# Modulated random-feature attention layer followed by a top-1 routed expert layer

A Trainium2 kernel in raw Bass, and a series of changes to it. Each change is traced through the code, then its result is given.

Sixteen batches of 512 rows pass through normalisation, random-feature attention, a residual and a top-1 gate, with each compute engine running its own pipelined `batch` steps, partly unrolled and partly in a `Fori`. GpSimd scatters the routed rows into per-expert lists in DRAM, and the vector engine builds a table of blocks from the expert counts, a first part from 13 batches and a second part at the end. The expert phase then runs 72 blocks of 128 rows in turns of eight: the sync engine loads a block into `xin`, PE and the scalar engine apply the two expert matrices with a Gelu between, the vector engine finishes the row and GpSimd stores it. The eight PSUM banks are shared under several names, bank `I` serving the gate, the ranks, the counts and the table. Semaphores with running counts are all that orders the engines.

## The inputs

The reference program's inputs, by name, type and shape:

~~~text
L0_attn_x: float32 [16, 512, 128]
L0_attn_Wq: float32 [128, 128]
L0_attn_bq: float32 [128]
L0_attn_Wk: float32 [128, 128]
L0_attn_bk: float32 [128]
L0_attn_Wv: float32 [128, 128]
L0_attn_bv: float32 [128]
L0_attn_Wo: float32 [128, 128]
L0_attn_bo: float32 [128]
L0_attn_orf: float32 [32, 8]
L0_ffn_gate_W: float32 [128, 8]
L0_ffn_gate_b: float32 [8]
L0_ffn_W1: float32 [8, 128, 512]
L0_ffn_b1: float32 [8, 512]
L0_ffn_W2: float32 [8, 512, 128]
L0_ffn_b2: float32 [8, 128]
L0_c: float32 [16, 128]
L0_wmod: float32 [128, 768]
~~~

## The kernel

This version passes the check below. Parts that the changes do not touch are left out, as marked.

~~~python
from contextlib import ExitStack
import numpy as np
import concourse.bass as bass
from concourse import mybir
F32 = mybir.dt.float32
BF16 = mybir.dt.bfloat16
I32 = mybir.dt.int32
ACT = mybir.ActivationFunctionType
ALU = mybir.AluOpType
AX = mybir.AxisListType
B, L, D = 16, 512, 128
NH, DH, M = 16, 8, 32
E, DFF = 8, 512
P = 128
LT = L // P
NT = B * LT
NC = NH * M // P
CW = D // NC
FC = DFF // P
NBLK = NT + E
U = 8
R4 = 4
KNOWN = B - 3
EARLY = (KNOWN * L - E * (P - 1) + P - 1) // P // U * U
PITCH = NT * P + P
PADROW = E * PITCH
H2, X2, GT, ID, PW = 0, D, 2 * D, 3 * D, 3 * D + 8
NOROW = 1 << 20
FEPS = 1e-6
LNEPS = 1e-5
GMIN = 0.25
WB2, WB1 = DFF, DFF + D
WB = WB1 + FC
KP = P + 2
ROWS = 4
GA, SB, CB, GB = range(ROWS)
W_KA, W_KB, W_QA, W_QB, W_V, W_O = (i * P for i in range(6))
W_ORF = 6 * P
W_GATE = W_ORF + 2 * P
W_BIAS = W_GATE + CW
W_CT = W_BIAS + 4
W_END = W_CT + B
C_ID, C_MASK, C_TRI, C_NORM = 0, P, 2 * P, 3 * P
C_PREF = C_NORM + 2 * P
C_LIST = C_PREF + E
C_NUM = C_LIST + E
C_PAD = C_NUM + LT
C_P = C_PAD + 1
C_END = C_P + 1
R_BV, R_BO, R_GB = 0, D, 2 * D
R_END = R_GB + E
class Batch:
    def __init__(self, i, r):
        self.i, self.r = i, r
        self.v, self.half, self.par = 2 * i + r, i + r // 2, r % 2
    def __add__(self, n):
        return Batch(self.i, self.r + n)
def over_batches(eng, batch):
    batch(Batch(0, 0), first=True)
    batch(Batch(0, 1), second=True)
    batch(Batch(0, 2))
    with eng.Fori(1, B // 2 - 2) as i:
        batch(Batch(i, 1))
        batch(Batch(i, 2))
    batch(Batch(B // 2 - 2, 1))
    batch(Batch(B // 2 - 2, 2), ahead=False)
    batch(Batch(B // 2 - 1, 1), ahead=False, last=True)
class Steps:
    def __init__(self, eng, sem, base):
        self.eng, self.sem, self.base, self.n = eng, sem, base, 0
    def mark(self, instruction):
        instruction.then_inc(self.sem, 1)
        self.n += 1
    def wait(self):
        self.eng.wait_ge(self.sem, self.base + self.n)
def build(nc, x, weights, consts, rows, wmod, firsts, w2, out):
    lists = nc.dram_tensor("experts_lists", [PADROW + P, PW], F32).ap()
    mods = nc.dram_tensor("modulation_rows", [B, ROWS * D], F32).ap()
    with ExitStack() as ctx:
        def sb(name, shape, dt=F32):
            return ctx.enter_context(nc.sbuf_tensor(name, shape, dt))
        def pb(name):
            return ctx.enter_context(nc.psum_tensor(name, [P, 512], F32))
        def sem(name):
            return ctx.enter_context(nc.semaphore(name))
# ... lines 86 to 157 left out
        F = [pb("ps_feat0"), pb("ps_feat1")]
        KV, G = pb("ps_kv"), pb("ps_den")
        H, I = pb("ps_out"), pb("ps_gate")
        PJ = [pb("ps_proj0"), pb("ps_proj1")]
        HID = [F[0], F[1], KV, G]
        XT = H
        Y = PJ
# ... lines 165 to 247 left out
        block = ctx.enter_context(nc.Block())
        def apart(eng):
            eng.wait_ge(s_w, 16)
        def snapped(eng, value):
            return value if isinstance(value, int) else eng.snap(value)
        @block.sync
        def _(sp):
# ... lines 255 to 263 left out
            sp.dma_start(rsb[:], rows).then_inc(s_r, 16)
            sp.wait_ge(s_modr, 1)
            sp.dma_start(mods, modrow[:, :, :].rearrange("b r d -> b (r d)")).then_inc(s_mrow, 16)
            sp.wait_ge(s_mrow, 16)
# ... lines 268 to 270 left out
            with sp.Fori(1, B // 2) as i:
                for parity in range(2):
                    sp.wait_ge(s_x[parity], 16 * i)
                    load_x(2 * i + parity, parity)
            sp.dma_start(firsts_sb[:], firsts).then_inc(s_w1, 16)
            sp.dma_start(w2sb[:, :].rearrange("p (e c d) -> p e c d", e=E, c=FC),
                         w2.rearrange("e (c p) d -> p e c d", p=P)).then_inc(s_w2, 16)
            sp.wait_ge(s_pset, 5)
            sp.dma_start(lists[PADROW:PADROW + P, :], padding[:]).then_inc(s_pad, 16)
            def load_block(k, u):
                row = sp.value_load(blk_row[0:1, bass.ds(k, 1)], min_val=0, max_val=PADROW)
                sp.dma_start(xin[u][:], lists[bass.ds(row, P), :]).then_inc(s_xin[u], 16)
            def load_turns(start, stop):
                with sp.Fori(start, stop) as i:
                    for u in range(U):
                        sp.wait_ge(s_yb, i * U + (u + 1))
                        load_block(i * U + (U + u), u)
            for n in range(2):
                sp.wait_ge(s_scat[n], 16 * LT * ((KNOWN + 1 - n) // 2))
            sp.wait_ge(s_blk, 1)
            for u in range(U):
                load_block(u, u)
            load_turns(0, EARLY // U - 1)
            sp.wait_ge(s_cnti, 1)
            for e in range(E):
                count = sp.value_load(cnt_i[0:1, e:e + 1], min_val=0, max_val=NT * P)
                sp.dma_start(lists[bass.ds(count + e * PITCH, P), :], padding[:]).then_inc(s_pad, 16)
            for n in range(2):
                sp.wait_ge(s_scat[n], 16 * LT * B // 2)
            sp.wait_ge(s_pad, 16 * (E + 1))
            sp.wait_ge(s_blk, 2)
            load_turns(EARLY // U - 1, NBLK // U - 1)
        @block.gpsimd
        def _(pool):
            g_ = nc.gpsimd
            g_.memset(mhalf[:], -0.5).then_inc(s_pset, 1)
            g_.memset(padding[:], 0.0).then_inc(s_pset, 1)
            for n in range(2):
                g_.memset(pay[n][:, :, ID:PW], 0.0).then_inc(s_pset, 1)
            def rstd(b, which):
                ve, out_, ready, done = ((ve1, rstd1, s_var1, s_rstd1), (ve2, rstd2, s_var2, s_rstd2))[which]
                pool.wait_ge(ready, b.v + 1)
                g_.tensor_tensor(out_[:], ve[:], mhalf[:], ALU.pow).then_inc(done, 1)
            def gated(b, first=False):
                ga = modb[:, bass.ds(b.v, 1), GA, :]
                if not first:
                    apart(pool)
                    pool.wait_ge(s_xb, b.v)
                g_.tensor_tensor(bog[:], rsb[:, R_BO:R_BO + D], ga.squeeze(1), ALU.mult).then_inc(s_bog, 1)
                apart(pool)
                pool.wait_ge(s_bog, b.v + 1)
                pool.wait_ge(s_xn1, b.v + 1)
                xt = xall[:, bass.ds(b.v * LT, LT), :]
                g_.tensor_tensor(xt, xt, bog[:, :].unsqueeze(1).to_broadcast([P, LT, D]), ALU.add)\
                    .then_inc(s_xb, 1)
                if not first:
                    apart(pool)
                    pool.wait_ge(s_op, b.v)
                g_.tensor_tensor(wo[:], wsb[:, W_O:W_O + D], ga.squeeze(1), ALU.mult).then_inc(s_wo, 1)
            def experts_input(b):
                h2 = pay[b.par][:, :, H2:H2 + D]
                apart(pool)
                pool.wait_ge(s_xn2, b.v + 1)
                g_.tensor_tensor(h2, xn2[:], modb[:, bass.ds(b.v, 1), CB, :].to_broadcast([P, LT, D]), ALU.mult)\
                    .then_inc(s_h2m, 1)
                apart(pool)
                pool.wait_ge(s_h2m, b.v + 1)
                g_.tensor_tensor(h2, h2, modb[:, bass.ds(b.v, 1), SB, :].to_broadcast([P, LT, D]), ALU.add)\
                    .then_inc(s_h2, 1)
            def scatter(b, tiles=range(LT)):
                value = snapped(pool, b.v + 1)
                apart(pool)
                pool.wait_ge(s_slot, value)
                pool.wait_ge(s_gb, value)
                for t in tiles:
                    g_.indirect_dma_start(out=lists, in_=pay[b.par][:, t, :], in_offset=None,
                                          out_offset=bass.IndirectOffsetOnAxis(ap=slot[b.par][:, t:t + 1], axis=0))\
                        .then_inc(s_scat[b.par], 16)
            def batch(b, first=False, second=False, last=False, ahead=True):
                if first:
                    pool.wait_ge(s_r, 16)
                    pool.wait_ge(s_mb, 16)
                gated(b, first)
                if not first:
                    rstd(b + -1, 1)
                    experts_input(b + -1)
                if not first and not second:
                    scatter(b + -2)
                if ahead:
                    rstd(b + 2, 0)
            rstd(Batch(0, 0), 0)
            rstd(Batch(0, 1), 0)
            over_batches(pool, batch)
            end = Batch(0, B)
            scatter(end + -2)
            rows_out = out.rearrange("b l d -> (b l) d")
            last_row = pool.to_reg(B * L - 1)
            def store(k, u):
                value = pool.to_reg(k + 1)
                apart(pool)
                pool.wait_ge(s_yb, value)
                g_.indirect_dma_start(out=rows_out, in_=yb[u][:], in_offset=None,
                                      out_offset=bass.IndirectOffsetOnAxis(ap=ids[u][:, 0:1], axis=0),
                                      bounds_check=last_row, oob_is_err=False).then_inc(s_yout[u], 16)
            between = {1: lambda: rstd(end + -1, 1), 3: lambda: experts_input(end + -1)}
            for t in range(LT):
                between[U - 1 + t] = lambda t=t: scatter(end + -1, [t])
            for k in range(2 * U):
                store(k, k % U)
                if k in between:
                    between[k]()
            with pool.Fori(2, NBLK // U) as i:
                for u in range(U):
                    store(i * U + u, u)
            for u in range(U):
                pool.wait_ge(s_yout[u], 16 * NBLK // U)
        @block.scalar
        def _(act):
            a = nc.scalar
            act.wait_ge(s_w, 16)
            a.activation(silu[:, 0, :], wsb[:, W_CT:W_CT + B], ACT.Exp, scale=-1.0).then_inc(s_silue, 1)
            def squares(b, i):
                act.wait_ge(s_proj, 5 * b.v + i + 1)
                a.activation(stack[i][64:128, :], PJ[i % 2][64:128, :], ACT.Square,
                             bias=wsb[64:128, W_BIAS + i:W_BIAS + i + 1]).then_inc(s_sq, 1)
            def values(b, i):
                a.activation(stack[i][0:64, :], PJ[i % 2][0:64, :], ACT.Identity,
                             bias=wsb[0:64, W_BIAS + i:W_BIAS + i + 1]).then_inc(s_qv, 1)
            def feature(b, j):
                act.wait_ge(s_feat, 2 * NC * b.v + j + 1)
                src = F[j % 2][:, :]
                if j < LT:
                    dst, src = kf[:, j, :, 0:P], src.rearrange("p (c m) -> p c m", c=NC)
                else:
                    dst = qf[:, j - LT, :]
                a.activation(dst, src, ACT.Exp).then_inc(s_exp, 1)
            def h2T_copy(b):
                act.wait_ge(s_h2t, b.v + 1)
                a.activation(h2T[:], I[:], ACT.Copy).then_inc(s_h2T, 1)
            def gate_rows(b):
                if not (isinstance(b.half, int) and b.half == 0):
                    value = snapped(act, 16 * LT * b.half)
                    apart(act)
                    act.wait_ge(s_scat[b.par], value)
                a.activation(pay[b.par][:, :, GT:GT + D],
                             modb[:, bass.ds(b.v, 1), GB, :].to_broadcast([P, LT, D]), ACT.Copy).then_inc(s_gb, 1)
            def batch(b, first=False, second=False, last=False, ahead=True):
                for j in range(2 * NC):
                    feature(b, j)
                if not last:
                    squares(b + 1, 0)
                act.wait_ge(s_kvt, b.v + 1)
                a.activation(kvm[:], G[:, 0:2 * P], ACT.Copy).then_inc(s_kvm, 1)
                if not last:
                    squares(b + 1, 1)
                if not first:
                    h2T_copy(b + -1)
                act.wait_ge(s_den, b.v + 1)
                act.wait_ge(s_eps, b.v + 1)
                a.activation(den[:], G[:], ACT.Identity, bias=kveps[:, 1:2]).then_inc(s_denp, 1)
                if not last:
                    for n in (2, 3):
                        squares(b + 1, n)
                        values(b + 1, n)
                if first:
                    act.wait_ge(s_mb, 16)
                if not first:
                    gate_rows(b + -1)
# ... lines 439 to 444 left out
            def copy_xT(k, u):
                act.wait_ge(s_bt, k + 1)
                a.activation(xT[u % 2][:], XT[:, 0:P], ACT.Copy).then_inc(s_bT, 1)
            def turn(i, last=False, between={}):
                for u in range(U):
                    if not (last and u == U - 1):
                        copy_xT(i * U + (u + 1), u + 1)
                    act.wait_ge(s_hid, i * U + (u + 1))
                    for c in range(FC):
                        ins = a.activation(g[u % R4][:, c * P:(c + 1) * P], HID[u % R4][:, c * P:(c + 1) * P],
                                           ACT.Gelu, bias=firsts_c[u % R4][:, WB1 + c:WB1 + c + 1])
                    ins.then_inc(s_gelu, 1)
                    for step in between.get(u, []):
                        step()
            copy_xT(0, 0)
            turn(0, between={6: [lambda: h2T_copy(end + -1), lambda: gate_rows(end + -1)]})
            with act.Fori(1, NBLK // U - 1) as i:
                turn(i)
            turn(NBLK // U - 1, last=True)
        @block.vector
        def _(dve):
            v = nc.vector
            v.memset(ones32[:], 1.0).then_inc(s_set, 1)
            v.memset(kf[:, :, :, P:KP], FEPS).then_inc(s_set, 1)
            v.memset(ones_bf[:], 1.0).then_inc(s_set, 1)
            v.memset(seen[:], 0.0).then_inc(s_set, 1)
            dve.wait_ge(s_silue, 1)
            v.tensor_scalar(silu[:, 1, :], silu[:, 0, :], 1.0, None, ALU.add).then_inc(s_set, 1)
            dve.wait_ge(s_set, 5)
            v.reciprocal(silu[:, 2, :], silu[:, 1, :]).then_inc(s_set, 1)
# ... lines 475 to 480 left out
            v.scalar_tensor_tensor(out=feat_w[:], in0=wsb[:, W_ORF:W_ORF + 2 * P], scalar=float(DH ** -0.25),
                                   in1=csb[:, C_NORM:C_NORM + 2 * P], op0=ALU.mult, op1=ALU.add).then_inc(s_fw, 1)
            v.tensor_copy(tri[:], csb[:, C_TRI:C_TRI + P]).then_inc(s_fw, 1)
            dve.wait_ge(s_modp, 1)
            v.tensor_copy(sa[:], F[0][:, 0:B])
            v.tensor_scalar(ca1[:], F[0][:, B:2 * B], 1.0, None, ALU.add).then_inc(s_cols, 1)
            v.tensor_copy(modrow[:, SB, :], I[0:B, 0:D])
            v.tensor_scalar(modrow[:, CB, :], I[0:B, D:2 * D], 1.0, None, ALU.add)
# ... lines 489 to 492 left out
            dve.wait_ge(s_set, 7)
            v.tensor_scalar(gsign[:, :, :], gsign[:, :, :], -1.0, None, ALU.add).then_inc(s_set, 1)
            dve.wait_ge(s_set, 8)
            for n, row, gate in gates:
# ... lines 497 to 499 left out
            for n, row, gate in gates:
                ins = v.scalar_tensor_tensor(out=modrow[:, row, :], in0=modrow[:, row, :], scalar=GMIN,
                                             in1=gsign[:, n, :], op0=ALU.max, op1=ALU.mult)
            ins.then_inc(s_modr, 1)
            def stats(b, which):
                st, mv, ve, step, ready = ((st1, mv1, ve1, s_ln1, s_var1), (st2, mv2, ve2, s_ln2, s_var2))[which]
# ... lines 506 to 517 left out
                v.scalar_tensor_tensor(out=ve[:], in0=mv[:, :, 2], scalar=0.25, in1=mv[:, :, 1],
                                       op0=ALU.mult, op1=ALU.add).then_inc(ready, 1)
            def ln_row(b, which, t):
                if which:
                    return pay[b.par][:, t, X2:X2 + D]
                return xall[:, bass.ds(b.v * LT + t, 1), :].squeeze(1)
            def first_stats(b):
                value = snapped(dve, 16 * (b.half + 1))
                apart(dve)
                dve.wait_ge(s_x[b.par], value)
                stats(b, 0)
            def normalise(b, which, first=False):
                mv, rstd, xn, rdy, done = ((mv1, rstd1, xn1, s_rstd1, s_xn1), (mv2, rstd2, xn2, s_rstd2, s_xn2))[which]
                dve.wait_ge(rdy, b.v + 1)
                if not first:
                    dve.wait_ge(s_h2m if which else s_t1, b.v)
                for t in range(LT):
                    ins = v.tensor_scalar(xn[:, t, :], ln_row(b, which, t), mv[:, t, 0:1], rstd[:, t:t + 1],
                                          ALU.subtract, ALU.mult)
                ins.then_inc(done, 1)
            def modulate(b):
                dve.wait_ge(s_t1, b.v + 1)
                v.tensor_scalar(hT[:], H[:], ca1[:, bass.ds(b.v, 1)], sa[:, bass.ds(b.v, 1)], ALU.mult, ALU.add)\
                    .then_inc(s_hT, 1)
            def values(b, i):
                dve.wait_ge(s_proj, 5 * b.v + i + 1)
                v.tensor_scalar(stack[i][0:64, :], PJ[i % 2][0:64, :], wsb[0:64, W_BIAS + i:W_BIAS + i + 1], None,
                                ALU.add).then_inc(s_kval, 1)
            def v_values(b):
                dve.wait_ge(s_proj, 5 * b.v + 5)
                v.tensor_tensor(v_sb[:], PJ[0][:, :].rearrange("p (t d) -> p t d", t=LT),
                                rsb[:, R_BV:R_BV + D].unsqueeze(1).to_broadcast([P, LT, D]), ALU.add).then_inc(s_v, 1)
            def kv_values(b, first=False):
                dve.wait_ge(s_kv, b.v + 1)
                if not first:
                    dve.wait_ge(s_denp, b.v)
                v.scalar_tensor_tensor(out=kvT[:, 0:P], in0=KV[:, 0:P], scalar=KV[:, P:P + 1], in1=mask,
                                       op0=ALU.add, op1=ALU.mult, accum_out=kvsum[:, 0:1])
                v.scalar_tensor_tensor(out=kvT[:, P:2 * P], in0=KV[:, 256:256 + P], scalar=float(L * FEPS), in1=mask,
                                       op0=ALU.add, op1=ALU.mult, accum_out=kvsum[:, 1:2]).then_inc(s_kvT, 1)
                dve.wait_ge(s_kvT, b.v + 1)
                v.tensor_scalar(kveps[:], kvsum[:], FEPS, None, ALU.mult).then_inc(s_eps, 1)
            def attention(b):
# ... lines 561 to 564 left out
                v.scalar_tensor_tensor(out=oT[:], in0=KV[:], scalar=kveps[:, 0:1], in1=rden[:],
                                       op0=ALU.add, op1=ALU.mult).then_inc(s_oT, 1)
            def residual(b, bank=H):
                dve.wait_ge(s_op, b.v + 1)
                dve.wait_ge(s_xb, b.v + 1)
                if not (isinstance(b.half, int) and b.half == 0):
                    dve.wait_ge(s_scat[b.par], 16 * LT * b.half)
                v.tensor_tensor(pay[b.par][:, :, X2:X2 + D], bank[:, :].rearrange("p (t d) -> p t d", t=LT),
                                xall[:, bass.ds(b.v * LT, LT), :], ALU.add).then_inc(s_x2, 1)
            def second_stats(b):
                value = snapped(dve, b.v + 1)
                apart(dve)
                dve.wait_ge(s_x2, value)
                stats(b, 1)
            def gateT(b):
                dve.wait_ge(s_lg, b.v + 1)
                v.tensor_copy(lgT[:], I[:, 0:P]).then_inc(s_lgT, 1)
            def experts(b):
                s = Steps(dve, s_rt, 8 * b.v)
                tb = lambda r: r.unsqueeze(1).to_broadcast([P, LT, E])
                eb = lambda r: r.unsqueeze(2).to_broadcast([P, LT, E])
                dve.wait_ge(s_lgt, b.v + 1)
                s.mark(v.tensor_tensor(lg[:], I[:, P:2 * P].rearrange("p (t c) -> p t c", t=LT)[:, :, 0:E],
                                       tb(rsb[:, R_GB:R_GB + E]), ALU.add))
                s.wait()
                s.mark(v.tensor_reduce(out=top[:], in_=lg[:], op=ALU.max, axis=AX.X))
                s.wait()
                s.mark(v.tensor_tensor(eq[:], lg[:], eb(top[:, :]), ALU.is_ge))
                s.wait()
                s.mark(v.tensor_tensor(eq[:], eq[:], tb(csb[:, C_PREF:C_PREF + E]), ALU.mult))
                s.wait()
                s.mark(v.tensor_reduce(out=top[:], in_=eq[:], op=ALU.max, axis=AX.X))
                s.wait()
                v.tensor_tensor(oh[:], eq[:], eb(top[:, :]), ALU.is_equal).then_inc(s_oh, 1)
            def slots(b):
                s = Steps(dve, s_rt, 8 * b.v + 5)
                dve.wait_ge(s_rank, b.v + 1)
                v.tensor_reduce(out=ohsum[:], in_=oh[:, :, :].rearrange("p t e -> p e t"), op=ALU.add, axis=AX.X)
                s.mark(v.tensor_tensor(rk[:], I[:, 2 * P:2 * P + LT * E].rearrange("p (t e) -> p t e", t=LT),
                                       csb[:, C_LIST:C_LIST + E].unsqueeze(1).to_broadcast([P, LT, E]), ALU.add))
                s.wait()
                v.tensor_tensor(seen[:], seen[:], ohsum[:], ALU.add).then_inc(s_seen, 1)
                v.tensor_copy(pay[b.par][:, :, ID:ID + 1].bitcast(I32), num[:, :].unsqueeze(2))
                s.mark(v.tensor_tensor(rk[:], rk[:], oh[:], ALU.mult))
                s.wait()
                v.tensor_scalar(num[:], num[:], float(L), None, ALU.add)
                s.mark(v.tensor_reduce(out=slot_f[:], in_=rk[:], op=ALU.add, axis=AX.X))
                s.wait()
                v.tensor_copy(slot[b.par][:], slot_f[:]).then_inc(s_slot, 1)
            def table(part):
                s = Steps(dve, s_end, steps[0])
                counts = I[:, 2 * P + LT * E:2 * P + LT * E + E]
                dve.wait_ge(s_cnt, part + 1)
                if part == 0:
                    dve.wait_ge(s_lgt, KNOWN + 1)
                if part == 0:
                    s.mark(v.tensor_copy(cnt_b[:], counts))
                else:
                    v.tensor_copy(cnt_i[:], counts).then_inc(s_cnti, 1)
                    s.mark(v.tensor_scalar(nblk[:], counts, float(P - 1), None, ALU.add))
                    s.wait()
                    s.mark(v.tensor_copy(cnt_b[:], nblk[:]))
                s.wait()
                s.mark(v.tensor_scalar(cnt_b[:], cnt_b[:], P.bit_length() - 1, None, ALU.arith_shift_right))
                s.wait()
                s.mark(v.tensor_copy(nblk[:], cnt_b[:]))
                s.wait()
                if part == 0:
                    s.mark(v.memset(done[:], 0.0))
                    s.wait()
                s.mark(v.tensor_tensor(nblk[:], nblk[:], done[:, 0:E], ALU.subtract))
                s.wait()
                v.scalar_tensor_tensor(out=jump[:], in0=nblk[:], scalar=-1.0, in1=done[:, 1:E + 1],
                                       op0=ALU.mult, op1=ALU.add)
                s.mark(v.tensor_tensor_scan(out=endblk[:], data0=ones32[:, 0:E], data1=nblk[:], initial=0.0,
                                            op0=ALU.mult, op1=ALU.add))
                s.wait()
                s.mark(v.tensor_tensor(jump[:], jump[:], done[:, 0:E], ALU.subtract))
                s.wait()
                s.mark(v.tensor_scalar(jump[:], jump[:], float(PITCH // P), None, ALU.add))
                s.wait()
                number = csb[:, C_P:C_P + 1]
                v.scalar_tensor_tensor(out=tmp[:, 0, :], in0=endblk[:], scalar=number, in1=ones32[:, 0:E],
                                       op0=ALU.is_le, op1=ALU.mult, accum_out=tab[:, 0:1])
                s.mark(v.scalar_tensor_tensor(out=tmp[:, 1, :], in0=endblk[:], scalar=number, in1=jump[:],
                                              op0=ALU.is_le, op1=ALU.mult, accum_out=tab[:, 1:2]))
                s.wait()
                v.tensor_scalar(tab[:, 0:1], tab[:, 0:1], float(E - 1), None, ALU.min)
                s.mark(v.tensor_scalar(tab[:, 1:2], tab[:, 1:2], number, done[:, 0:1], ALU.add, ALU.add))
                s.wait()
                v.tensor_scalar(tab[:, 1:2], tab[:, 1:2], float(P), float(PADROW), ALU.mult, ALU.min)\
                    .then_inc(s_tab, 1)
                if part == 0:
                    s.mark(v.tensor_scalar(endblk[:], endblk[:], float(EARLY), None, ALU.min))
                    dve.wait_ge(s_tab, 1)
                    s.wait()
                    v.tensor_copy(done[:, 0:1], endblk[:, 0:1])
                    s.mark(v.tensor_tensor(done[:, 1:E], endblk[:, 1:E], endblk[:, 0:E - 1], ALU.subtract))
                    s.wait()
                steps[0] += s.n
            def table_rows(part):
                at, n = (0, EARLY) if part == 0 else (EARLY, NBLK - EARLY)
                dve.wait_ge(s_tabT, part + 1)
                v.tensor_copy(blk_e[0:1, at:at + n], I[0:1, 0:n])
                v.tensor_copy(blk_row[0:1, at:at + n], I[0:1, P:P + n]).then_inc(s_blk, 1)
                dve.wait_ge(s_blk, part + 1)
            steps = [0]
            def batch(b, first=False, second=False, last=False, ahead=True):
                v_values(b)
                if not last:
                    normalise(b + 1, 0)
                if last:
                    table(0)
                if not first and not second:
                    experts(b + -2)
                if not first:
                    residual(b + -1)
                if not first:
                    second_stats(b + -1)
                if not last:
                    modulate(b + 1)
                if not first:
                    normalise(b + -1, 1, first=second)
                kv_values(b, first)
                if last:
                    table_rows(0)
                if not first and not second:
                    slots(b + -2)
                if not last:
                    values(b + 1, 0)
                    values(b + 1, 1)
                if ahead:
                    first_stats(b + 2)
                attention(b)
                if not first:
                    gateT(b + -1)
            start, end = Batch(0, 0), Batch(0, B)
            first_stats(start)
            normalise(start, 0, first=True)
            dve.wait_ge(s_cols, 1)
            first_stats(start + 1)
            modulate(start)
            values(start, 0)
            values(start, 1)
            dve.wait_ge(s_r, 16)
            over_batches(dve, batch)
            dve.wait_ge(s_w1, 16)
            def expert_of(k):
                return dve.value_load(blk_e[0:1, bass.ds(k, 1)], min_val=0, max_val=E - 1)
            def copy_firsts(i, u):
                k = i * U + u
                e = expert_of(k)
                if not (isinstance(k, int) and k < R4):
                    apart(dve)
                    dve.wait_ge(s_yst, 2 * k - (2 * R4 - 1))
                v.tensor_copy(firsts_c[u % R4][:], firsts_sb[:, bass.ds(e * WB, WB)]).then_inc(s_fc, 1)
            def result(i, u):
                k = i * U + u
                y, token = yb[u % U], ids[u % U]
                dve.wait_ge(s_y, k + 1)
                if not (isinstance(k, int) and k < U):
                    dve.wait_ge(s_yout[u % U], 16 * (i + u // U))
                v.tensor_tensor(y[:], Y[u % 2][:, 0:D], firsts_c[u % R4][:, WB2:WB2 + D], ALU.add).then_inc(s_yst, 1)
                v.tensor_copy(token[:], xin[u % U][:, ID:ID + 1].bitcast(I32))
                dve.wait_ge(s_yst, 2 * k + 1)
                v.tensor_tensor(y[:], y[:], xin[u % U][:, GT:GT + D], ALU.mult).then_inc(s_yst, 1)
                dve.wait_ge(s_yst, 2 * k + 2)
                v.tensor_tensor(y[:], y[:], xin[u % U][:, X2:X2 + D], ALU.add).then_inc(s_yb, 1)
            def turn(i, first=False, last=False, between={}):
                for u in range(U):
                    if not (first and u < 2):
                        result(i, u - 2)
                    if not (last and u >= U - 2):
                        copy_firsts(i, u + 2)
                    for step in between.get(u, []):
                        step()
            copy_firsts(0, 0)
            copy_firsts(0, 1)
            turn(0, first=True, between={
                0: [lambda: experts(end + -2)],
# ... lines 745 to 760 left out
        def _(pe):
# ... lines 762 to 776 left out
            def project(b, i, first=False):
                if i == 0:
                    pe.wait_ge(s_hT, b.v + 1)
                    if not first:
                        pe.wait_ge(s_v, b.v)
                elif i == 1 and not first:
                    pe.wait_ge(s_qv, 2 * b.v)
                elif i in (2, 3):
                    pe.wait_ge(s_kval, 2 * b.v + i - 1)
                    pe.wait_ge(s_sq, 4 * b.v + i - 1)
                elif i == 4:
                    pe.wait_ge(s_qv, 2 * b.v + 1)
                if i < 4:
                    mm(PJ[i % 2][:, :], wsb[:, i * P:(i + 1) * P], hT[:], start=True, stop=True).then_inc(s_proj, 1)
                else:
                    for t in range(LT):
                        ins = mm(PJ[0][:, t * P:(t + 1) * P], hT[:, t * P:(t + 1) * P], wsb[:, W_V:W_V + D],
                                 start=True, stop=True)
                    ins.then_inc(s_proj, 1)
            def feature(b, j, first=False):
                if not (first and j < 2):
                    pe.wait_ge(s_exp, 2 * NC * b.v + j - 1)
                if j == 0:
                    pe.wait_ge(s_kval, 2 * b.v + 2)
                    pe.wait_ge(s_sq, 4 * b.v + 2)
                if j == LT:
                    pe.wait_ge(s_qv, 2 * b.v + 2)
                ps = F[j % 2]
                if j < LT:
                    for half in range(2):
                        ins = mm(ps[:, half * 2 * P:(half + 1) * 2 * P], stack[half][:, j * P:(j + 1) * P],
                                 feat_w[:], start=True, stop=True)
                else:
                    c = j - LT
                    ins = mm(ps[:, :], feat_w[:, (c % 2) * P:(c % 2 + 1) * P], stack[2 + c // 2][:], start=True, stop=True)
                ins.then_inc(s_feat, 1)
            def kv_product(b, first=False):
                pe.wait_ge(s_exp, 2 * NC * b.v + LT)
                pe.wait_ge(s_v, b.v + 1)
                if not first:
                    pe.wait_ge(s_oT, b.v)
                for t in range(LT):
                    for c in range(NC):
                        mm(KV[c * CW:(c + 1) * CW, 0:P + 1], v_sb[:, t, c * CW:(c + 1) * CW], kf[:, t, c, 0:P + 1],
                           start=(t == 0), stop=(t == LT - 1))
                for t in range(LT):
                    for c in range(NC):
                        ins = mm(KV[c * CW:(c + 1) * CW, 256:256 + P], ones32[:], kf[:, t, c, 0:P],
                                 start=(t == 0), stop=(t == LT - 1))
                ins.then_inc(s_kv, 1)
            def kv_transpose(b):
                pe.wait_ge(s_kvT, b.v + 1)
# ... lines 829 to 842 left out
            def out_project(b, last=False, bank=H):
                pe.wait_ge(s_oT, b.v + 1)
                pe.wait_ge(s_wo, b.v + 1)
                if last:
                    pe.wait_ge(s_slot, B - 1)
                else:
                    pe.wait_ge(s_hT, b.v + 2)
                for t in range(LT):
                    ins = mm(bank[:, t * P:(t + 1) * P], oT[:, t * P:(t + 1) * P], wo[:], start=True, stop=True)
                ins.then_inc(s_op, 1)
            def transpose_h2(b, first=False):
                pe.wait_ge(s_h2, b.v + 1)
                if not first:
                    pe.wait_ge(s_slot, b.v)
                for t in range(LT):
                    ins = tr(I[:, t * P:(t + 1) * P], pay[b.par][:, t, H2:H2 + D], ident)
                ins.then_inc(s_h2t, 1)
            def gate(b):
                pe.wait_ge(s_h2T, b.v + 1)
                for t in range(LT):
                    ins = mm(I[t * CW:(t + 1) * CW, 0:P], wsb[:, W_GATE:W_GATE + CW], h2T[:, t * P:(t + 1) * P],
                             start=True, stop=True)
                ins.then_inc(s_lg, 1)
            def gate_transpose(b):
                pe.wait_ge(s_lgT, b.v + 1)
                tr(I[:, P:2 * P], lgT[:], ident).then_inc(s_lgt, 1)
            def rank(b, first=False):
                pe.wait_ge(s_oh, b.v + 1)
                if not first:
                    pe.wait_ge(s_seen, b.v)
                out_ = I[:, 2 * P:2 * P + LT * E].rearrange("p (t e) -> p t e", t=LT)
                mm(out_, tri[:], oh[:], start=True, stop=False)
                for t in range(1, LT):
                    mm(out_[:, t:LT, :], ones_bf[:], oh[:, 0:LT - t, :], start=False, stop=False)
                mm(out_, ones_bf[:], seen[:, :].unsqueeze(1).to_broadcast([P, LT, E]), start=False, stop=True)\
                    .then_inc(s_rank, 1)
            def count(part):
                pe.wait_ge(s_seen, B if part else KNOWN)
                mm(I[:, 2 * P + LT * E:2 * P + LT * E + E], ones_bf[:], seen[:], start=True, stop=True)\
                    .then_inc(s_cnt, 1)
            def table_transpose(part):
                pe.wait_ge(s_tab, part + 1)
                for n in range(2):
                    ins = tr(I[0:1, n * P:(n + 1) * P], tab[:, n:n + 1], ident)
                ins.then_inc(s_tabT, 1)
            def batch(b, first=False, second=False, last=False, ahead=True):
                feature(b, 0, first)
                feature(b, 1, first)
                project(b, 4)
                if last:
                    pe.wait_ge(s_lgT, KNOWN + 1)
                    count(0)
                if not first and not second:
                    gate_transpose(b + -2)
                if not first:
                    out_project(b + -1)
                for j in range(2, LT + 2):
                    feature(b, j)
                if not last:
                    transpose_xn(b + 1, first)
                kv_product(b, first)
                if not first and not second:
                    rank(b + -2, first=isinstance(b.v, int) and b.v == 2)
                if last:
                    table_transpose(0)
                feature(b, LT + 2)
                feature(b, LT + 3)
                if not last:
                    project(b + 1, 0)
                kv_transpose(b)
                if not last:
                    project(b + 1, 1)
                if not first:
                    transpose_h2(b + -1, first=second)
                attend(b)
                if not last:
                    project(b + 1, 2)
                    project(b + 1, 3)
                if not first:
                    gate(b + -1)
            pe.wait_ge(s_modr, 1)
            pe.wait_ge(s_fw, 3)
            pe.wait_ge(s_set, 4)
            start, end = Batch(0, 0), Batch(0, B)
            transpose_xn(start, first=True)
            for i in range(4):
                project(start, i, first=True)
            over_batches(pe, batch)
            pe.wait_ge(s_blk, 1)
            pe.wait_ge(s_w2, 16)
            def transpose_block(k, u, loads):
                pe.wait_ge(s_xin[u % U], 16 * loads)
                tr(XT[:, 0:P], xin[u % U][:, H2:H2 + D], ident).then_inc(s_bt, 1)
            def hidden(k, u):
                pe.wait_ge(s_fc, k + 1)
                pe.wait_ge(s_bT, k + 1)
                for c in range(FC):
                    ins = mm(HID[u % R4][:, c * P:(c + 1) * P], firsts_c[u % R4][:, c * P:(c + 1) * P], xT[u % 2][:],
                             start=True, stop=True)
                ins.then_inc(s_hid, 1)
            def second(k, u, early=False):
                e = pe.value_load(blk_e[0:1, bass.ds(k, 1)], min_val=0, max_val=E - 1)
                pe.wait_ge(s_gelu, k + 1)
                if not early:
                    pe.wait_ge(s_yst, 2 * k - 3)
                for c in range(FC):
                    ins = mm(Y[u % 2][:, 0:D], g[u % R4][:, c * P:(c + 1) * P], w2sb[:, bass.ds(e * DFF + c * D, D)],
                             start=(c == 0), stop=(c == FC - 1))
                ins.then_inc(s_y, 1)
            def turn(i, first=False, last=False, between={}):
                for u in range(U):
                    k = i * U + u
                    if first and u == 2:
                        pe.wait_ge(s_oT, B)
                    hidden(k, u)
                    if not (last and u == U - 1):
                        transpose_block(k + 1, u + 1, i + 1 + (u + 1) // U)
                    if not (first and u < 2):
                        second(k - 2, (u - 2) % U, early=first and u < 4)
                    for step in between.get(u, []):
                        step()
            transpose_block(0, 0, 1)
            turn(0, first=True, between={
                0: [lambda: gate_transpose(end + -2)],
                1: [lambda: rank(end + -2)],
                2: [lambda: out_project(end + -1, last=True, bank=I)],
                6: [lambda: transpose_h2(end + -1)],
                7: [lambda: gate(end + -1)]})
            turn(1, between={
                0: [lambda: gate_transpose(end + -1)],
                1: [lambda: rank(end + -1)],
                2: [lambda: count(1)],
                4: [lambda: table_transpose(1)]})
            pe.wait_ge(s_blk, 2)
            with pe.Fori(2, NBLK // U - 1) as i:
                turn(i)
            turn(NBLK // U - 1, last=True)
            for u in range(2):
                second(NBLK - 2 + u, U - 2 + u)
def program(nc, ins, outs):
    build(nc, *ins, *outs)
_OUT = (B, L, D)
def _constants():
    c = np.zeros((P, C_END), np.float32)
    p = np.arange(P)
# ... lines 988 to 999 left out
def kernel(L0_attn_x, L0_attn_Wq, L0_attn_bq, L0_attn_Wk, L0_attn_bk, L0_attn_Wv, L0_attn_bv, L0_attn_Wo,
# ... lines 1001 to 1032 left out
    aps = [nc.dram_tensor(n, v.shape, mybir.dt.from_np(v.dtype), kind="ExternalInput").ap()
           for n, v in arrays.items()]
    out = nc.dram_tensor("out", _OUT, F32, kind="ExternalOutput").ap()
# ... lines 1036 to 1039 left out
~~~

## The check

Each version is built for the chip and then run in the instruction-level simulator with its race detector on. The run must end, and the outputs must be finite and agree with the reference within bounds. A version can fail by a data race (a PSUM bank conflict among them), a semaphore race, a deadlock, NaN or inf, wrong values, a read of memory that it has not written, or a refusal by the build. The simulator fills memory that was never written with NaN and refuses most reads of bytes that still belong to an earlier tile.

## Change 1, to the kernel above

~~~diff
--- before.py
+++ after.py
@@ -616,8 +616,6 @@
                 counts = I[:, 2 * P + LT * E:2 * P + LT * E + E]
                 dve.wait_ge(s_cnt, part + 1)
                 if part == 0:
-                    dve.wait_ge(s_lgt, KNOWN + 1)
-                if part == 0:
                     s.mark(v.tensor_copy(cnt_b[:], counts))
                 else:
                     v.tensor_copy(cnt_i[:], counts).then_inc(s_cnti, 1)
@@ -889,11 +887,10 @@
                 feature(b, 0, first)
                 feature(b, 1, first)
                 project(b, 4)
-                if last:
-                    pe.wait_ge(s_lgT, KNOWN + 1)
-                    count(0)
                 if not first and not second:
                     gate_transpose(b + -2)
+                if last:
+                    count(0)
                 if not first:
                     out_project(b + -1)
                 for j in range(2, LT + 2):
~~~

The change moves `count(0)` behind `gate_transpose(b + -2)` in the last batch, and drops the PE wait on `s_lgT` before it and the `s_lgt` wait in `table(0)`. Two things are to be checked: whether `count(0)` writes bank `I` only after `gateT` has read it, and whether `table(0)` reads `counts` while no matrix write to bank `I` can be under way.

In the last batch `b` is 15, so `gate_transpose(b + -2)` serves batch 13 and opens with `pe.wait_ge(s_lgT, b.v + 1)`, a wait for 14. The 14th increment of `s_lgT` comes from `gateT(13)`, whose `tensor_copy` reads `I[:, 0:P]`. `KNOWN + 1` is also 14, so the same wait still stands ahead of `count(0)` on PE. Its own wait for `s_seen` at 13 adds that `slots(12)` has read its ranks. `count(0)` therefore writes behind these reads.

`table(0)` waits for `s_cnt` at 1. The Trainium skill, "TensorE: Matmul & The Clock Gate", states that matrix instructions start and complete in program order, so this count also shows the transpose finished. After `count(0)`, PE writes `H`, `F` and `KV` until `rank(13)`, which waits for `s_oh` at 14. `experts(13)` raises it and stands behind `table(0)`, where `s.wait()` holds the vector engine until the copy of `counts` has completed. No matrix write to `I` can meet that read.

Verdict: it passes the check.

Result: the version passed the check.

## Change 2, to the kernel above

~~~diff
--- before.py
+++ after.py
@@ -20,6 +20,7 @@
 NBLK = NT + E
 U = 8
 R4 = 4
+DVE_ADDS = 2 * U - 2
 KNOWN = B - 3
 EARLY = (KNOWN * L - E * (P - 1) + P - 1) // P // U * U
 PITCH = NT * P + P
@@ -290,11 +291,12 @@
             sp.wait_ge(s_blk, 1)
             for u in range(U):
                 load_block(u, u)
-            load_turns(0, EARLY // U - 1)
+            load_turns(0, 2)
             sp.wait_ge(s_cnti, 1)
             for e in range(E):
                 count = sp.value_load(cnt_i[0:1, e:e + 1], min_val=0, max_val=NT * P)
                 sp.dma_start(lists[bass.ds(count + e * PITCH, P), :], padding[:]).then_inc(s_pad, 16)
+            load_turns(2, EARLY // U - 1)
             for n in range(2):
                 sp.wait_ge(s_scat[n], 16 * LT * B // 2)
             sp.wait_ge(s_pad, 16 * (E + 1))
@@ -365,6 +367,11 @@
             scatter(end + -2)
             rows_out = out.rearrange("b l d -> (b l) d")
             last_row = pool.to_reg(B * L - 1)
+            def add(k, u):
+                value = pool.to_reg(2 * k + 2)
+                apart(pool)
+                pool.wait_ge(s_yst, value)
+                g_.tensor_tensor(yb[u][:], yb[u][:], xin[u][:, X2:X2 + D], ALU.add).then_inc(s_yb, 1)
             def store(k, u):
                 value = pool.to_reg(k + 1)
                 apart(pool)
@@ -374,13 +381,16 @@
                                       bounds_check=last_row, oob_is_err=False).then_inc(s_yout[u], 16)
             between = {1: lambda: rstd(end + -1, 1), 3: lambda: experts_input(end + -1)}
             for t in range(LT):
-                between[U - 1 + t] = lambda t=t: scatter(end + -1, [t])
+                between[U + t] = lambda t=t: scatter(end + -1, [t])
             for k in range(2 * U):
+                if k >= DVE_ADDS:
+                    add(k, k % U)
                 store(k, k % U)
                 if k in between:
                     between[k]()
             with pool.Fori(2, NBLK // U) as i:
                 for u in range(U):
+                    add(i * U + u, u)
                     store(i * U + u, u)
             for u in range(U):
                 pool.wait_ge(s_yout[u], 16 * NBLK // U)
@@ -457,7 +467,7 @@
                     for step in between.get(u, []):
                         step()
             copy_xT(0, 0)
-            turn(0, between={6: [lambda: h2T_copy(end + -1), lambda: gate_rows(end + -1)]})
+            turn(0, between={7: [lambda: h2T_copy(end + -1), lambda: gate_rows(end + -1)]})
             with act.Fori(1, NBLK // U - 1) as i:
                 turn(i)
             turn(NBLK // U - 1, last=True)
@@ -728,8 +738,9 @@
                 v.tensor_copy(token[:], xin[u % U][:, ID:ID + 1].bitcast(I32))
                 dve.wait_ge(s_yst, 2 * k + 1)
                 v.tensor_tensor(y[:], y[:], xin[u % U][:, GT:GT + D], ALU.mult).then_inc(s_yst, 1)
-                dve.wait_ge(s_yst, 2 * k + 2)
-                v.tensor_tensor(y[:], y[:], xin[u % U][:, X2:X2 + D], ALU.add).then_inc(s_yb, 1)
+                if isinstance(k, int) and k < 2 * U:
+                    dve.wait_ge(s_yst, 2 * k + 2)
+                    v.tensor_tensor(y[:], y[:], xin[u % U][:, X2:X2 + D], ALU.add).then_inc(s_yb, 1)
             def turn(i, first=False, last=False, between={}):
                 for u in range(U):
                     if not (first and u < 2):
~~~

The change hands later blocks' `X2` addition to a GpSimd `add`, splits the early `load_turns` around the padding stores, and delays the last `scatter`, `h2T_copy` and `gate_rows`. Two things are to be checked: whether `result` and `add` together raise `s_yb` exactly once per block, in order, and whether the moved waits on `s_cnti`, `s_slot` and `s_h2t` form no cycle.

`result` handles k = 8i + u − 2. Turns 0 and 1, called with a Python `i`, give k = 0 to 13, where the guard keeps the vector engine's add: 14 increments of `s_yb`. In a looped turn `k` is no `int`, and an unrolled turn behind the loop has `k` above 15, so from 14 on `result` ends with its second `s_yst` increment. GpSimd adds where `k >= DVE_ADDS`, which is 14, and throughout its loop, 16 to 71. `add(14)` waits for `s_yst` at 30, which `result(14)` raises behind the add of `result(13)`. Each block counts once, in order.

`load_turns(0, 2)` ends with `s_yb` at 16. That needs `second(15)`, behind `pe.wait_ge(s_blk, 2)`, and `table(1)` raises `s_cnti` before `table_rows(1)` raises `s_blk`. The `s_cnti` wait is then already met.

While `scatter(15)` awaits `s_slot`, stores 0 to 8 are issued, enough for every `result` up to 16. `slots(15)` raises `s_slot` before `result(9)`, since `count(1)` awaits its `s_seen` ahead of `second(9)`. `h2T_copy(15)` follows Gelu 7, which needs `hidden(7)` and `transpose_block(8)`; PE issues both, and `transpose_h2(15)`, before `gate(15)` waits for the copy. No cycle closes.

Verdict: it passes the check.

Result: the version passed the check.

## Change 3, on top of change 1

~~~diff
--- before.py
+++ after.py
@@ -671,10 +671,10 @@
                 v_values(b)
                 if not last:
                     normalise(b + 1, 0)
+                if not first and not second:
+                    experts(b + -2)
                 if last:
                     table(0)
-                if not first and not second:
-                    experts(b + -2)
                 if not first:
                     residual(b + -1)
                 if not first:
@@ -887,10 +887,11 @@
                 feature(b, 0, first)
                 feature(b, 1, first)
                 project(b, 4)
+                if last:
+                    pe.wait_ge(s_lgT, KNOWN + 1)
+                    count(0)
                 if not first and not second:
                     gate_transpose(b + -2)
-                if last:
-                    count(0)
                 if not first:
                     out_project(b + -1)
                 for j in range(2, LT + 2):
~~~

The change runs `experts(b + -2)` before `table(0)` in the last batch, and puts `count(0)`, with a wait on `s_lgT`, before `gate_transpose(b + -2)`. Two things are to be checked: whether the read of `counts` in `table(0)` is ordered after the write of `gate_transpose` to bank `I`, and whether that read is ordered before `rank(b + -2)` writes bank `I`.

`experts(13)` opens with `dve.wait_ge(s_lgt, b.v + 1)`, a wait for 14, which `gate_transpose(13)` meets on completing. It now stands before `table(0)` on the vector engine, so the copy of `counts` is issued after the transpose has finished. That read is ordered behind the transpose, and behind `count(0)` through `s_cnt`.

`rank(13)` waits for `s_oh` at 14 and `s_seen` at 13. The 13th `s_seen` comes from `slots(12)`, in batch 14. The 14th `s_oh` comes from the last instruction of `experts(13)`, now issued before `table(0)`. PE's other waits on the vector engine between `gate_transpose(13)` and `rank(13)` are `s_oT` at 15, `s_hT` at 16 and `s_v` at 16, all raised before `experts(13)` starts.

So once `s_oh` rises, the first matmul of `rank` may write columns 256 to 287 of `I` while `v.tensor_copy(cnt_b[:], counts)` reads columns 288 to 295, in the same bank on the same 128 partitions. PE knows only that the `is_equal` step is complete. The copy behind it is unordered against the write: a data race.

Verdict: it fails with a data race.

Result: the version failed with a data race.

~~~text
PsumBankConflict: PSUM bank conflict (core 0): PE WRITE(ps_gate) and the earlier DVE READ(ps_gate) both use PSUM bank 5, partitions 0-31, and nothing orders them: the earlier instruction is DVE instruction #798 and engine PE is only synchronized with DVE instructions through #797. Two engines may not access one 2048-byte PSUM bank within the same 32-partition quadrant at the same time, reads included and whether or not their bytes overlap (here partitions 0-127 on DVE and 0-127 on PE): the bank is one single-ported RAM per partition and the hardware does not arbitrate. On trn2 the NEFF runs to completion and NRT reports TRAINIUM_NC_ERROR_TYPE_PSUM_COLLISION (NRT_EXEC_COMPLETED_WITH_ERR, code 1004), a colliding read can return corrupted data and a colliding Activation or DVE write is mostly dropped; measured for every pairing of a PE write, an Activation read or write and a DVE read or write in one block, clean across quadrants and across banks. Order the two with a semaphore wait, or put them on different banks. (neuron-cc's scheduler fences such pairs, in a pass concourse does not run; Tile serializes the accesses to each PSUM bank.)
[cut]
~~~

## Change 4, to the kernel above

~~~diff
--- before.py
+++ after.py
@@ -20,6 +20,7 @@
 NBLK = NT + E
 U = 8
 R4 = 4
+DVE_ADDS = 2 * U - 2
 KNOWN = B - 3
 EARLY = (KNOWN * L - E * (P - 1) + P - 1) // P // U * U
 PITCH = NT * P + P
@@ -290,7 +291,7 @@
             sp.wait_ge(s_blk, 1)
             for u in range(U):
                 load_block(u, u)
-            load_turns(0, EARLY // U - 1)
+            load_turns(0, 2)
             sp.wait_ge(s_cnti, 1)
             for e in range(E):
                 count = sp.value_load(cnt_i[0:1, e:e + 1], min_val=0, max_val=NT * P)
~~~

The change defines `DVE_ADDS` and ends the first `load_turns` call at turn 2 instead of `EARLY // U - 1`. Two things are to be checked: whether the `load_turns` calls together load every block that `transpose_block` awaits on `s_xin`, and whether `s_cnti` can be reached with only the blocks loaded before the sync engine waits on it.

Straight code loads blocks 0 to 7, and turn i of `load_turns` loads blocks 8i + 8 to 8i + 15. `load_turns(0, 2)` thus brings blocks 8 to 23, while the last call starts at `EARLY // U - 1`, which is 4, with block 40. No line loads blocks 24 to 39. `xin[0]` receives blocks 0, 8 and 16, so `s_xin[0]` stops at 48, but `transpose_block(24)`, in turn 2 at u = 7, awaits 16 × 4 = 64.

`s_cnti` is raised by `table(1)`, after `count(1)` in PE's turn 1. That turn transposes no block beyond 16, so the 24 loaded blocks suffice. The sync engine passes this wait and the padding stores and reaches turn 4, whose first wait is for `s_yb` at 33.

PE stands at `transpose_block(24)`, before `second(21)`, so `s_y` is 21. `result(21)` needs 22, which leaves `s_yb` at 21. PE waits for a load, the sync engine for `s_yb` at 33 from the vector engine, and the vector engine for `s_y` from PE. The circle is closed and the kernel deadlocks.

Verdict: it deadlocks.

Result: the version deadlocked.

~~~text
DeadlockException: Deadlock detected!
simulate(): machine quiescent with 12 timeline(s) still parked — deadlock:
  Core 0: PE waits for SP, SP waits for DVE, DVE waits for PE.
  The program has branches, so an instruction said to be still to come may never run.
  Core 0: PE is stuck at I-5995 (Matmult, kernel.py:936): block_in0 (Sem173) is 48 and must be >= 64. SP I-573 (DMACopy, kernel.py:283) would add 16, but comes 5 instructions after I-6574, where SP is stuck.
  Core 0: SP is stuck at I-6574 (FusedRegOps, just before kernel.py:282): result_ready (Sem187) is 21 and must be >= 33. DVE I-3321 (TensorTensor, kernel.py:733) adds 1 on each pass of its loop, and DVE is stuck in that loop at I-3601; 17 more instructions would add to it.
  Core 0: DVE is stuck at I-3
~~~

## Change 5, on top of change 1

~~~diff
--- before.py
+++ after.py
@@ -666,6 +666,15 @@
                 v.tensor_copy(blk_e[0:1, at:at + n], I[0:1, 0:n])
                 v.tensor_copy(blk_row[0:1, at:at + n], I[0:1, P:P + n]).then_inc(s_blk, 1)
                 dve.wait_ge(s_blk, part + 1)
+            def expert_of(k):
+                return dve.value_load(blk_e[0:1, bass.ds(k, 1)], min_val=0, max_val=E - 1)
+            def copy_firsts(i, u):
+                k = i * U + u
+                e = expert_of(k)
+                if not (isinstance(k, int) and k < R4):
+                    apart(dve)
+                    dve.wait_ge(s_yst, 2 * k - (2 * R4 - 1))
+                v.tensor_copy(firsts_c[u % R4][:], firsts_sb[:, bass.ds(e * WB, WB)]).then_inc(s_fc, 1)
             steps = [0]
             def batch(b, first=False, second=False, last=False, ahead=True):
                 v_values(b)
@@ -681,13 +690,18 @@
                     second_stats(b + -1)
                 if not last:
                     modulate(b + 1)
-                if not first:
+                if not first and not last:
                     normalise(b + -1, 1, first=second)
                 kv_values(b, first)
                 if last:
+                    normalise(b + -1, 1)
                     table_rows(0)
                 if not first and not second:
                     slots(b + -2)
+                if last:
+                    dve.wait_ge(s_w1, 16)
+                    copy_firsts(0, 0)
+                    copy_firsts(0, 1)
                 if not last:
                     values(b + 1, 0)
                     values(b + 1, 1)
@@ -697,25 +711,11 @@
                 if not first:
                     gateT(b + -1)
             start, end = Batch(0, 0), Batch(0, B)
-            first_stats(start)
-            normalise(start, 0, first=True)
-            dve.wait_ge(s_cols, 1)
             first_stats(start + 1)
-            modulate(start)
             values(start, 0)
             values(start, 1)
             dve.wait_ge(s_r, 16)
             over_batches(dve, batch)
-            dve.wait_ge(s_w1, 16)
-            def expert_of(k):
-                return dve.value_load(blk_e[0:1, bass.ds(k, 1)], min_val=0, max_val=E - 1)
-            def copy_firsts(i, u):
-                k = i * U + u
-                e = expert_of(k)
-                if not (isinstance(k, int) and k < R4):
-                    apart(dve)
-                    dve.wait_ge(s_yst, 2 * k - (2 * R4 - 1))
-                v.tensor_copy(firsts_c[u % R4][:], firsts_sb[:, bass.ds(e * WB, WB)]).then_inc(s_fc, 1)
             def result(i, u):
                 k = i * U + u
                 y, token = yb[u % U], ids[u % U]
@@ -887,10 +887,11 @@
                 feature(b, 0, first)
                 feature(b, 1, first)
                 project(b, 4)
+                if last:
+                    pe.wait_ge(s_lgT, KNOWN + 1)
+                    count(0)
                 if not first and not second:
                     gate_transpose(b + -2)
-                if last:
-                    count(0)
                 if not first:
                     out_project(b + -1)
                 for j in range(2, LT + 2):
~~~

The change repeats the first two `copy_firsts` inside the last batch while their old calls before `turn(0)` stay, moves that batch's `normalise` behind `kv_values`, drops `start`'s statistics, normalisation and modulation, and puts `count(0)` before `gate_transpose`. Two things are to be checked: whether the read of `counts` in `table(0)` stays apart from `gate_transpose`'s write to bank `I`, and whether `s_var1`, `s_xn1` and `s_hT` reach every awaited count.

`count(0)` now stands before `gate_transpose(b + -2)`, and `table(0)` waits only for `s_cnt` at 1 before it copies `counts`. At that moment the transpose for batch 13 may be writing `I[:, P:2 * P]`, in the same bank. The read is not kept apart from it. This fault lies in the last batch, however, and the engines must first get through their start.

The vector engine's start is now `first_stats(start + 1)` and then `values(start, 0)`. Batch 0's increments of `s_var1`, `s_xn1` and `s_hT` are gone, as are its steps on `s_ln1`. If the omitted lines of `stats` count their steps from `b.v`, as `experts` does with `8 * b.v`, the vector engine already stops inside `first_stats(start + 1)`, at a step wait on `s_ln1` that includes batch 0's steps. GpSimd opens with two `rstd` calls that wait for `s_var1` at 1 and 2, with a single `stats` call ahead of `batch`.

PE's `project(start, 0)` waits for `s_hT` at 1. The only raiser left is `modulate(b + 1)` inside `batch`, behind `values(start, 0)`, which waits for `s_proj` at 1. The first increment of `s_proj` is that of `project(start, 0)`. Even past that step wait, PE would wait for the vector engine and the vector engine for PE, with `s_proj` at 0, so the kernel deadlocks long before the last batch.

Verdict: it deadlocks.

Result: the version deadlocked.

~~~text
DeadlockException: Deadlock detected!
simulate(): machine quiescent with 43 timeline(s) still parked — deadlock:
  core 0 I-109: parked on SemWait { wait: SyncWait { sync_type: semaphore, id: 165, ant_name: Some("rows_scattered_even"), wait_mode: sem_ge_imm, wait_value: Some(448), wait_reg: None }, receive_overhead_ns: 0 }
  core 0 I-1245: parked on SemWait { wait: SyncWait { sync_type: semaphore, id: 129, ant_name: Some("projections"), wait_mode: sem_ge_imm, wait_value: Some(1), wait_reg: None }, receive_overhead_ns: 8 }
  core 0 I-1247: parked on DeviceAcquire { device: Engine { engine: Activation, component: WAIT_STAGE }, role: OTHER, parts: DeviceParts { mask: 65535, mode: 0 } }
  core 0 I-1249: parked on DeviceAcquire { device: Engine { engine: Activation, component: WAIT_STAGE }, role: OTHER, parts: DeviceParts { mask: 65535, mode: 0 } }
[cut]
~~~
